# A change to a kernel

A Trainium2 kernel in raw Bass. Each change is traced through the code before it is run; then its result is given, and at the end why.

## The inputs

From the reference program:

~~~python
kernel_name = 'mk_xattn_ffn_d2_seqx_r8_66b887'
~~~

The reference program's inputs, by name, type and shape:

~~~text
x: float32 [4, 256, 512]
ctx_4096: float32 [4, 1601, 512]
L0_xattn_Wq: float32 [512, 512]
L0_xattn_bq: float32 [512]
L0_xattn_Wk: float32 [512, 512]
L0_xattn_bk: float32 [512]
L0_ffn_w_up: float32 [2048, 512]
L0_ffn_w_down: float32 [512, 2048]
L1_xattn_Wq: float32 [512, 4096]
L1_xattn_Wk: float32 [512, 512]
L1_xattn_Wv: float32 [512, 512]
L1_xattn_Wo: float32 [4096, 512]
L1_ffn_base_W: float32 [512, 512]
L1_ffn_gate_W: float32 [28, 512]
L1_ffn_lora_A: float32 [28, 8, 512]
L1_ffn_lora_B: float32 [28, 512, 8]
~~~

## The kernel

This version passes the check below. Parts that the changes do not touch are left out, as marked.

~~~python
import concourse.bass as bass
from concourse import mybir
from contextlib import ExitStack
import math
fp32 = mybir.dt.float32
fp16 = mybir.dt.float16
bf16 = mybir.dt.bfloat16
u32 = mybir.dt.uint32
ALU = mybir.AluOpType
ACT = mybir.ActivationFunctionType
AX = mybir.AxisListType
NB = 4
NTOK = 256
QT = NTOK // 128
NT = NB * QT
D = 512
DC = D // 128
NC = 1601
# ... lines 19 to 23 left out
KVH = 4
GRP = 8
HD = 128
NK = NTOK + NC
KT1 = -(-NK // 128)
NCP = NC + NC % 2
NKP = NTOK + NCP
# ... lines 31 to 34 left out
SX = 64.0
SW = 1024.0
SQ = 512.0
SP_ = 4096.0
def banks(n):
    return [(o, min(512, n - o)) for o in range(0, n, 512)]
CUT0 = banks(NC)
def mm3(nc, out, a, b, start, stop):
    nc.tensor.matmul(out, a[0], b[0], start=start, stop=False)
    nc.tensor.matmul(out, a[0], b[1], start=False, stop=False)
    return nc.tensor.matmul(out, a[1], b[0], start=False, stop=stop)
class Chain:
    def __init__(self, eng, sem, base=0):
        self.eng, self.sem, self.base, self.n = eng, sem, base, 0
    def __call__(self, ins):
        self.n += 1
        ins.then_inc(self.sem, 1)
        self.eng.wait_ge(self.sem, self.base + self.n)
# ... lines 53 to 58 left out
        last = row_moments(nc, K, n)
    chain(last)
    for n in range(NT):
        last = nc.vector.bn_aggr(mv[:, n, :], K["st"][:, n, :])
# ... lines 63 to 73 left out
def build(nc, x, ctx4, Wq0, bq0, Wk0, bk0, Wup, Wdn, Wq1, Wk1, Wv1, Wo1, baseW, gateW, loraA, loraB, out):
    k_scr = nc.dram_tensor("k_scr", (NB, KVH, 128, 2 * NCP), fp16, kind="Internal").ap()
    v_scr = nc.dram_tensor("v_scr", (NB, KVH, 128, KT0 * 2 * HD), fp16, kind="Internal").ap()
# ... lines 77 to 81 left out
        ps = keep.enter_context(nc.psum_tensor("ps", [128, 8, 512], fp32))
        K = {
            "id32": sbk("id32", [128, 128], fp32),
            "id16": sbk("id16", [128, 128], fp16),
            "x": sbk("x_all", [128, NT, D], fp32),
            "wk": sbk("wk_split", [128, 2, DC, 512], fp16),
            "wv": sbk("wv_split", [128, 2, DC, 512], fp16),
# ... lines 89 to 114 left out
def prepare(nc, ps, K, M, x, ctx4, Wq0, bq0, Wk0, bk0, Wk1, Wv1):
    with ExitStack() as c:
        def sb(name, shape, dt):
            return c.enter_context(nc.sbuf_tensor(name, shape, dt))
        def sem(name):
            return c.enter_context(nc.semaphore(name))
# ... lines 121 to 200 left out
def attention0(nc, ps, K, M, ctx4, Wq1, Wo1, Wup, Wdn, k_scr, v_scr, wq_scr, wo_scr):
    with ExitStack() as c:
        def sb(name, shape, dt):
            return c.enter_context(nc.sbuf_tensor(name, shape, dt))
        def sem(name):
            return c.enter_context(nc.semaphore("a_" + name))
# ... lines 207 to 210 left out
        pT = sb("probT0", [128, 2, KT0, 128], fp16)
# ... lines 212 to 216 left out
        qT = sb("qT0", [128, 2, DC, NTOK], fp16)
# ... lines 218 to 222 left out
        mx = sb("mx0", [128, QT, 8], fp32)
        rs = sb("rs0", [128, QT, 4], fp32)
# ... lines 225 to 239 left out
        NP = 16
# ... lines 241 to 246 left out
        xln_ready, chain_s = sem("xln_ready"), sem("chain")
        q_hi, q_lo = sem("q_hi"), sem("q_lo")
        s_ready, s_free, bias_ready = sem("s_ready"), sem("s_free"), sem("bias_ready")
# ... lines 250 to 306 left out
        def _(act):
# ... lines 308 to 313 left out
            def natural_hi(kt):
                nc.scalar.activation(nat[0:rows(kt), 0, kt, :], raw[0:rows(kt), kt, :], ACT.Copy,
                                     scale=SX).then_inc(nat_hi, 1)
# ... lines 317 to 322 left out
            def weights_hi(b, i):
                if i:
                    store_piece(b, i - 1)
                if i + 1 < NP:
                    load_piece(b, i + 1)
                act.wait_ge(w_loaded[i % 2], 16 * (b * (NP // 2) + i // 2 + 1))
                act.wait_ge(w_stored[i % 2], 16 * (b * (NP // 2) + i // 2 + 1))
                nc.scalar.activation(wspl[:, i % 2, 0, :], wraw[:, i % 2, :], ACT.Copy, scale=SW).then_inc(w_hi, 1)
            def exps(b, q, some):
                if some[0] == 0:
                    act.wait_ge(bias_ready, b * QT + q + 1)
                for j in some:
                    o, w = CUT0[j]
                    nc.scalar.activation(prob[:, o:o + w], ps[:, j, 0:w], ACT.Exp, bias=mx[:, q, 6:7],
                                         scale=1.0 / (SQ * SX), accum_out=rs[:, q, j:j + 1]).then_inc(s_free, 1)
            def keys_hi(b, h, some=range(4)):
                if some[0] == 0:
                    act.wait_ge(k_stored[h % 2], 16 * (2 * b + h // 2 + 1))
                for j in some:
                    o, w = CUT0[j]
                    act.wait_ge(p_ready, p_at(b, "k", h, j))
                    nc.scalar.activation(kst[:, h % 2, 0, o:o + w], pbank(pj["k", h, j])[:, 0:w], ACT.Copy,
                                         scale=1.0 / SW).then_inc(p_hi, 1)
# ... lines 346 to 359 left out
            with act.Fori(0, NB) as b:
# ... lines 361 to 370 left out
                for q in range(QT):
                    act.wait_ge(t_ready, t_at(b, "ln", q))
                    nc.scalar.activation(xT[:, 0, :, q * 128:(q + 1) * 128],
                                         tbank(tj["ln", q]).rearrange("p (c n) -> p c n", c=DC), ACT.Copy,
                                         scale=SX).then_inc(t_hi, 1)
                keys_hi(b, 0)
                for i in range(DC):
                    n = pj["q", i]
                    act.wait_ge(p_ready, p_at(b, "q", i))
                    nc.scalar.activation(q32[:, i, :], pbank(n)[:, 0:NTOK], ACT.Identity, bias=M["qb"][:, i:i + 1],
                                         scale=SQ / math.sqrt(D) / (SX * SW)).then_inc(p_free[n % 2], 1)
# ... lines 382 to 404 left out
        def _(dve):
            def lo(dst, src, scale, hi, done):
                nc.vector.scalar_tensor_tensor(dst, src, scale, hi, ALU.mult, ALU.subtract).then_inc(done, 1)
            def bias(b, q, h, chain):
# ... lines 409 to 433 left out
            def weights_lo(b, i):
                dve.wait_ge(w_hi, b * NP + i + 1)
                lo(wspl[:, i % 2, 1, :], wraw[:, i % 2, :], SW, wspl[:, i % 2, 0, :], w_lo)
# ... lines 437 to 445 left out
            def row_sum(b, q, chain):
                dve.wait_ge(s_free, 4 * (b * QT + q + 1) + 4)
                chain(nc.vector.reduce_sum(mx[:, q, 7:8], rs[:, q, :], AX.X))
                chain(nc.vector.reciprocal(mx[:, q, 7:8], mx[:, q, 7:8]))
                chain(nc.vector.tensor_scalar(mx[:, q, 7:8], mx[:, q, 7:8], 1.0 / (SP_ * SX), None, ALU.mult))
# ... lines 451 to 523 left out
        def _(pe):
# ... lines 525 to 536 left out
            def scores(b, q, some=range(4)):
                for j in some:
                    o, w = CUT0[j]
                    pe.wait_ge(s_free, 4 * (b * QT + q) + j + 1)
                    for i in range(DC):
                        last = mm3(nc, ps[:, j, 0:w], [qT[:, s, i, q * 128:(q + 1) * 128] for s in range(2)],
                                   [ctT[:, s, i, o:o + w] for s in range(2)], i == 0, i == DC - 1)
                if j == 3:
                    last.then_inc(s_ready, 1)
            def keys(b, h):
# ... lines 547 to 552 left out
            def turn(b, q, groups):
                for g in groups:
                    if g == 0:
                        pe.wait_ge(s_free, 4 * (b * QT + q + 1) + 4)
                    out = t_take(b, "p", q, g)
                    for kt in range(4 * g, min(4 * g + 4, KT0)):
                        o = (kt - 4 * g) * 128
                        last = nc.tensor.transpose(out[0:rows(kt), o:o + 128], prob[:, kt * 128:kt * 128 + rows(kt)],
                                                   K["id32"][:, :])
                    last.then_inc(t_ready, 1)
            def attend(b, q):
                out = p_take(b, "pv", q)
                n = tj["p", q, NG - 1]
                pe.wait_ge(t_free[n % 2], b * (TJ // 2) + n // 2 + 2)
                n = tj["p", q, NG - 2]
                pe.wait_ge(t_free[n % 2], b * (TJ // 2) + n // 2 + 2)
                for kt in range(KT0):
                    r = rows(kt)
                    last = mm3(nc, out, [pT[0:r, s, kt, :] for s in range(2)], [nat[0:r, s, kt, :] for s in range(2)],
                               kt == 0, kt == KT0 - 1)
                last.then_inc(p_ready, 1)
# ... lines 574 to 629 left out
def ffn0(nc, ps, K, Wup, Wdn):
    with ExitStack() as c:
        def sb(name, shape, dt):
            return c.enter_context(nc.sbuf_tensor(name, shape, dt))
        def sem(name):
            return c.enter_context(nc.semaphore("f_" + name))
# ... lines 636 to 643 left out
        with ExitStack() as w:
# ... lines 645 to 714 left out
            def _(act):
                n = 0
                for t in range(NWT):
                    for i in range(DC):
                        act.wait_ge(tr_s, n + 1)
                        nc.scalar.activation(upT[:, i, t * 512:(t + 1) * 512], ps[:, n % 4, 0:256].bitcast(bf16),
                                             ACT.Copy, scale=-1.0).then_inc(ev_s, 1)
                        n += 1
                for t in range(NWT):
                    for i in range(FC // 4):
                        act.wait_ge(tr_s, n + 1)
                        nc.scalar.activation(dnT[:, 4 * i:4 * i + 4, t * 128:(t + 1) * 128],
                                             ps[:, n % 4, 0:256].bitcast(bf16).rearrange("p (f n) -> p f n", f=4),
                                             ACT.Copy, scale=-1.0).then_inc(ev_s, 1)
# ... lines 729 to 737 left out
        unit = sb("unit", [128, QT], fp32)
        sh = sb("shf", [128, QT, 4], fp32)
        (chain_s, xq_ready, xt_ready, xt_done, up_ready, relu_done,
         hb_ready, ht_ready, ht_done, dn_ready, dn_done, unit_ready) = (sem(n) for n in (
# ... lines 742 to 747 left out
        def _(pe):
            pe.sem_inc(xt_done, 1)
            pe.sem_inc(dn_done, 1)
            pe.sem_inc(ht_done, 2)
            pe.sem_inc(relu_done, 4)
# ... lines 753 to 796 left out
        def _(act):
            def tokens(n, q):
                act.wait_ge(xt_ready, n + 1)
                nc.scalar.activation(xqT[:, q].rearrange("p c n -> p (c n)"), ps[:, 6, 0:256].bitcast(bf16),
                                     ACT.Copy).then_inc(xt_done, 1)
            def relu(n, q):
                act.wait_ge(unit_ready, n + 1)
                for j in range(4):
                    act.wait_ge(up_ready, 4 * n + j + 1)
                    nc.scalar.activation(hr[:, q, j * 512:(j + 1) * 512], ps[:, j, :], ACT.Relu,
                                         scale=unit[:, q:q + 1]).then_inc(relu_done, 1)
            def hidden(n):
                for g in range(4):
                    act.wait_ge(ht_ready, 4 * n + g + 1)
                    nc.scalar.activation(hT[:, 4 * g:4 * g + 4, :].rearrange("p t n -> p (t n)"),
                                         ps[:, 4 + g % 2, 0:256].bitcast(bf16), ACT.Copy).then_inc(ht_done, 1)
# ... lines 813 to 827 left out
        def _(dve):
# ... lines 829 to 833 left out
            def quantised_tokens(b, chain):
# ... lines 835 to 840 left out
                for q in range(QT):
# ... lines 842 to 847 left out
                    chain(nc.vector.tensor_scalar(xln[:, q, :], xln[:, q, :], sx[:, q, 1:2], MAGIC, ALU.mult, ALU.add))
                    nc.vector.tensor_scalar(xq[:, q, :], xln[:, q, :], MAGIC, 127.0, ALU.subtract,
                                            ALU.min).then_inc(xq_ready, 1)
            def quantised_hidden(n, q, chain, first=False):
                if not first:
# ... lines 853 to 855 left out
                chain(nc.vector.tensor_tensor_reduce(out=hq[:, :], in0=hr[:, q, :], in1=hr[:, q, :], scale=1.0, scalar=0.0,
                                                     op0=ALU.mult, op1=ALU.max, accum_out=sh[:, q, 0:1]))
                chain(nc.vector.tensor_scalar(sh[:, q, 0:1], sh[:, q, 0:1], sh[:, q, 3:4], None, ALU.max))
                chain(nc.vector.reciprocal(sh[:, q, 1:2], sh[:, q, 0:1]))
                chain(nc.vector.tensor_scalar(sh[:, q, 1:2], sh[:, q, 1:2], 127.0, None, ALU.mult))
                nc.vector.tensor_scalar(sh[:, q, 2:3], sh[:, q, 0:1], tot[:, 1, 1:2], 1.0 / 127.0, ALU.mult, ALU.mult)
                chain(nc.vector.tensor_scalar(hq[:, :], hq[:, :], sh[:, q, 1:2], MAGIC, ALU.mult, ALU.add))
                nc.vector.tensor_scalar(hb[:, q, :], hq[:, :], MAGIC, 127.0, ALU.subtract, ALU.min).then_inc(hb_ready, 1)
            def result(n, q):
                dve.wait_ge(dn_ready, n + 1)
                nc.vector.scalar_tensor_tensor(xs(n), ps[:, 7, :], sh[:, q, 2:3], xs(n), ALU.mult,
                                               ALU.add).then_inc(dn_done, 1)
            def body(b, more):
                chain = Chain(dve, chain_s, b * CHF + CHX + CHH)
                if more:
                    quantised_tokens(b + 1, chain)
                quantised_hidden(b * QT + 1, 1, chain)
                if more:
                    unit_of(1)
                result(b * QT, 0)
                if more:
                    quantised_hidden(b * QT + 2, 0, chain)
                result(b * QT + 1, 1)
                assert chain.n == (CHF if more else CHH), chain.n
            chain = Chain(dve, chain_s)
            quantised_tokens(0, chain)
            unit_of(1)
            quantised_hidden(0, 0, chain, first=True)
            with dve.Fori(0, NB - 1) as b:
                body(b, True)
            body(NB - 1, False)
# ... lines 887 to 900 stand in the diff
        def sem(name):
            return c.enter_context(nc.semaphore("c_" + name))
# ... lines 903 to 910 stand in the diff
            sp.dma_start(wq[:, :, :, :, :].rearrange("p i c s n -> p (i c) (s n)"),
                         wq_scr[bass.ds(kv, 1)].rearrange("a i p n -> p (a i) n")).then_inc(wq_loaded, 16)
        def load_wo(sp, kv):
            sp.dma_start(wo[:, :, :, :].rearrange("p i s n -> p i (s n)"),
                         wo_scr[bass.ds(kv, 1)].rearrange("a i p n -> p (a i) n")).then_inc(wo_loaded, 16)
        def load_keys(sp, kv, b):
            sp.dma_start(kb[:, b % 2, :, NTOK:NKP],
# ... lines 918 to 924 stand in the diff
            load_keys(sp, 0, 0)
            load_values(sp, 0, 0)
# ... lines 927 to 959 stand in the diff
                    rest(i * 2 + e, e, True)
            rest(NU - 2, 0, True)
# ... lines 962 to 1125 stand in the diff
                nc.vector.scalar_tensor_tensor(xs, ps[:, WB + q, :], 1.0 / (SX * SW), xs, ALU.mult,
# ... lines 1127 to 1203 stand in the diff
            def query(u, h):
                tok = tokens(u)
# ... lines 1206 to 1259 stand in the diff
                    if h == 0:
                        pe.wait_ge(wo_taken, u * QT + q + 1)
                    last = mm3(nc, ps[:, WB + q, :], [oT[:, h % 2, s, q * 128:(q + 1) * 128] for s in range(2)],
                               [wo[:, h, s, :] for s in range(2)], h == 0, h == GRP - 1)
                    if h == GRP - 1:
                        last.then_inc(wo_ready, 1)
            def step(u, e, h, lags, more):
                G = u * GRP + h
                pe.wait_ge(q_lo, G + 1)
                if h == 0:
# ... lines 1270 to 1344 stand in the diff
            return c.enter_context(nc.sbuf_tensor(name + tag, shape, dt))
        def sem(name):
            return c.enter_context(nc.semaphore(tag + "n_" + name))
        xln = sb("xlnn", [128, NT, D], fp32)
        stats = stats_tiles(sb, "n")
        mv, ve, yh = stats
        var_ready, pow_ready, chain_s, xln_ready, t_ready, t_hi, t_lo = (
            sem(n) for n in ("var_ready", "pow_ready", "chain", "xln_ready", "t_ready", "t_hi", "t_lo"))
        block = c.enter_context(nc.Block())
        @block.sync
        def _(sp):
            loads(sp)
        @block.gpsimd
        def _(pool):
            pool.wait_ge(var_ready, 1)
            nc.gpsimd.tensor_tensor(yh[:, 0, :], ve[:, :], K["mhalf"][:, :], ALU.pow).then_inc(pow_ready, 1)
        @block.vector
        def _(dve):
            def low(n):
                dve.wait_ge(t_hi, n + 1)
                nc.vector.scalar_tensor_tensor(xT[:, 1, :, n * 128:(n + 1) * 128],
                                               ps[:, n % 4, :].rearrange("p (c n) -> p c n", c=DC), scale,
                                               xT[:, 0, :, n * 128:(n + 1) * 128], ALU.mult,
                                               ALU.subtract).then_inc(t_lo, 1)
            layer_norm_stats(nc, dve, Chain(dve, chain_s), K, stats, var_ready, pow_ready, range(NT))
            for n in range(NT):
                nc.vector.tensor_scalar(xln[:, n, :], K["x"][:, n, :], mv[:, n, 0:1], yh[:, 2, n:n + 1],
                                        ALU.subtract, ALU.mult).then_inc(xln_ready, 1)
                if n >= 3:
                    low(n - 3)
            for n in range(NT - 3, NT):
                low(n)
        @block.tensor
        def _(pe):
            for n in range(NT):
# ... lines 1380 to 1382 left out
                for i in range(DC):
                    last = nc.tensor.transpose(ps[:, n % 4, i * 128:(i + 1) * 128],
                                               xln[:, n, i * 128:(i + 1) * 128], K["id32"][:, :])
                last.then_inc(t_ready, 1)
        @block.scalar
        def _(act):
            for n in range(NT):
                act.wait_ge(t_ready, n + 1)
                nc.scalar.activation(xT[:, 0, :, n * 128:(n + 1) * 128],
                                     ps[:, n % 4, :].rearrange("p (c n) -> p c n", c=DC), ACT.Copy,
                                     scale=scale).then_inc(t_hi, 1)
def ffn1(nc, ps, K, baseW, gateW, loraA, loraB, out):
    GA = NE + NR
    HR = NR // 2
    with ExitStack() as c:
        def sb(name, shape, dt):
            return c.enter_context(nc.sbuf_tensor(name, shape, dt))
        def sem(name):
            return c.enter_context(nc.semaphore("d_" + name))
# ... lines 1402 to 1418 left out
        loaded = [sem(f"loaded{i}") for i in range(4)]
# ... lines 1420 to 1428 left out
        (iota_s, w_ready, w_hi, w_lo, ga_ready, ga_free, top_s, ex_ready, hg_ready, ht_ready, ht_hi, ht_lo,
         y_ready, y_free, chain_s) = (sem(n) for n in (
             "iota", "w_ready", "w_hi", "w_lo", "ga_ready", "ga_free", "top", "ex_ready", "hg_ready",
             "ht_ready", "ht_hi", "ht_lo", "y_ready", "y_free", "chain"))
        stored = [sem(f"stored{i}") for i in range(2)]
# ... lines 1434 to 1467 left out
                    nc.tensor.transpose(o[:, 0:NE], graw[:, i * 128:(i + 1) * 128], K["id32"][0:NE, 0:NE])
# ... lines 1469 to 1514 left out
        def _(act):
            for n, (dst, w, r) in enumerate(prep):
                act.wait_ge(w_ready, n + 1)
                nc.scalar.activation(dst[0], ps[0:r, n % 4, 0:w], ACT.Copy, scale=SW).then_inc(w_hi, 1)
            def exp_gap(n):
                act.wait_ge(top_s, n + 1)
                nc.scalar.activation(tf[:, n % 2, 3:4], tf[:, n % 2, 2:3], ACT.Exp).then_inc(ex_ready, 1)
            exp_gap(0)
            for n in range(NT):
                act.wait_ge(ht_ready, n + 1)
                nc.scalar.activation(hgT[:, n % 2, 0], ps[0:HR, n % 2, 0:256].rearrange("p (r n) -> p r n", r=2),
                                     ACT.Copy, scale=SX).then_inc(ht_hi, 1)
# ... lines 1527 to 1594 left out
~~~

## The check

Each version is built for the chip and then run in the instruction-level simulator with its race detector on. The run must end, and the outputs must be finite and agree with the reference within bounds. A version can fail by a data race, a semaphore race, a deadlock, NaN or inf, wrong values, a read of memory that it has not written, or a refusal by the build. The simulator fills memory that was never written with NaN and refuses most reads of bytes that still belong to an earlier tile. The race detector takes semaphore waits and drains, with what follows from them, as order. Queue order serves between TensorE's matmuls and transposes, except in the row-tile case below; on another engine it does not order a compute instruction's write after an earlier compute instruction's read, whatever the distance. It also counts as data races, when nothing orders them, two engines on one PSUM bank and 32-partition quadrant, reads included; two matmuls from different row tiles of one tiling mode into one bank and quadrant; and two Pool instructions in which different Q7 cores both read or both write the same 16 partitions, the cores being counted from each operand's start partition. A wait on an engine's compute instruction covers its earlier compute instructions. Most reads of SBUF or PSUM bytes last written under another tensor's name are refused, padding included.

## Change 1, to the kernel above

~~~diff
--- before.py
+++ after.py
@@ -887,14 +887,12 @@
 def attention1(nc, ps, K, k_scr, v_scr, wq_scr, wo_scr):
     NKA = KT1 * 128
     LAST = NK - (KT1 - 1) * 128
-    CHK = [(k, min(4, KT1 - k)) for k in range(0, KT1, 4)]
-    NCK = len(CHK)
+    CUT1 = banks(NK)
+    HALF = [(0, 1024), (1024, NK - 1024)]
     NU = KVH * NB
-    PAIR = [(k, min(2, KT1 - k)) for k in range(0, KT1, 2)]
-    NP = len(PAIR)
-    OB, WB = 4, 6
-    VW = 2 * HD + 2
-    OW = HD + 2
+    PV0 = 8
+    LEAD = 4
+    OB, QB, WB = 4, 5, 6
     with ExitStack() as c:
         def sb(name, shape, dt):
             return c.enter_context(nc.sbuf_tensor(name, shape, dt))
@@ -903,8 +901,8 @@
         xT = sb("xT1", [128, 2, DC, NB * NTOK], fp16)
         wq = sb("wq_s", [128, DC, 2, 2, 512], fp16)
         wo = sb("wo_s", [128, GRP, 2, 512], fp16)
-        kb = sb("keys", [128, 2, 2, NKA], fp16)
-        vb = sb("values", [128, 2, KT1, VW], fp16)
+        kb = sb("keys", [128, 2, 2, NKP], fp16)
+        vb = sb("values", [128, 2, KT1, 2 * HD], fp16)
         wq_loaded, wo_loaded = sem("wq_loaded"), sem("wo_loaded")
         k_loaded, v_loaded = [sem(f"k_loaded{e}") for e in range(2)], [sem(f"v_loaded{e}") for e in range(2)]
         def load_wq(sp, kv):
@@ -918,7 +916,7 @@
                          k_scr[b, bass.ds(kv, 1)].rearrange("h p (s n) -> p (h s) n", s=2)
                          ).then_inc(k_loaded[b % 2], 16)
         def load_values(sp, kv, b):
-            sp.dma_start(vb[:, b % 2, QT:KT1, 0:2 * HD], v_scr[b, bass.ds(kv, 1)].rearrange(
+            sp.dma_start(vb[:, b % 2, QT:KT1, :], v_scr[b, bass.ds(kv, 1)].rearrange(
                 "h p (t n) -> p (h t) n", t=KT0)).then_inc(v_loaded[b % 2], 16)
         def first_loads(sp):
             load_wq(sp, 0)
@@ -927,33 +925,25 @@
             load_wo(sp, 0)
         layer_norm_turned(nc, ps, K, xT, SX, "c", first_loads)
         qT = sb("qT1", [128, 2, 2, NTOK], fp16)
-        s32 = sb("scores", [128, 2, KT1, NTOK], fp32)
-        pT = sb("probT1", [128, 2, 2, KT1, NTOK], fp16)
-        acc = sb("acc", [128, 4, NTOK], fp32)
-        rm = sb("row_max", [128, NTOK], fp32)
-        mcol = sb("max_col", [128, QT], fp32)
-        mrow = sb("max_row", [128, NTOK], fp32)
-        rs = sb("rs1", [128, QT], fp32)
-        o32 = sb("o32", [128, QT, HD], fp32)
+        sc = sb("weights32", [128, QT, NK], fp32)
+        hl = sb("weights16", [128, QT, 2, NKA], fp16)
+        pT = sb("weightsT", [128, 2, 2 * KT1, NTOK], fp16)
+        mx = sb("row_max", [128, QT, 3], fp32)
+        rs = sb("row_sum", [128, QT, 4], fp32)
         oT = sb("oT", [128, 2, 2, NTOK], fp16)
-        lnp = sb("ln_p", [128, 1], fp32)
-        s_ready, s_copied, sub_done, e_done, h_done, lo_done = (
-            sem(n) for n in ("s_ready", "s_copied", "sub_done", "e_done", "h_done", "lo_done"))
-        q_ready, q_hi, q_lo, rm_ready, mt_ready, mc_ready, mb_ready, mb_done = (
-            sem(n) for n in ("q_ready", "q_hi", "q_lo", "rm_ready", "mt_ready", "mc_ready", "mb_ready", "mb_done"))
-        pv_done, o_done, ot_ready, ot_hi, ot_lo, chain_s = (
-            sem(n) for n in ("pv_done", "o_done", "ot_ready", "ot_hi", "ot_lo", "chain"))
-        l_ready, l_hi, l_lo, wo_ready, wo_taken, consts = (
-            sem(n) for n in ("l_ready", "l_hi", "l_lo", "wo_ready", "wo_taken", "consts"))
+        s_ready, nb_ready, e_done, r_ready, h_done, lo_done = (
+            sem(n) for n in ("s_ready", "nb_ready", "e_done", "r_ready", "h_done", "lo_done"))
+        t_done = [sem(f"t_done{q}") for q in range(QT)]
+        q_ready, q_hi, q_lo, l_ready, l_hi, l_lo = (
+            sem(n) for n in ("q_ready", "q_hi", "q_lo", "l_ready", "l_hi", "l_lo"))
+        pv_done, ot_hi, ot_lo, wo_ready, wo_taken, consts, chain_s = (
+            sem(n) for n in ("pv_done", "ot_hi", "ot_lo", "wo_ready", "wo_taken", "consts", "chain"))
         block = c.enter_context(nc.Block())
-        small = [ps[:, 3, 0:NTOK], ps[:, 5, 0:NTOK]]
-        def scores_of(j):
-            return ps[:, j % 3, 0:PAIR[j][1] * NTOK]
-        def tiles(t, k, n):
-            return t[:, k:k + n, :].rearrange("p t n -> p (t n)")
-        def chunk(t, g):
-            return tiles(t, *CHK[g])
-        def units(eng, first, rest):
+        small = ps[:, QB, 0:NTOK]
+        turned = ps[:, OB, 0:NTOK]
+        def scores_half(f):
+            return ps[:, 2 * f:2 * f + 2, :].rearrange("p b n -> p (b n)")[:, 0:HALF[f][1]]
+        def units(first, rest, eng):
             first()
             with eng.Fori(0, NU // 2 - 1) as i:
                 for e in range(2):
@@ -962,164 +952,121 @@
             rest(NU - 1, 1, False)
         @block.sync
         def _(sp):
-            def keys_and_values(u, kv, b):
-                sp.wait_ge(s_ready, u * (GRP * NP) + 1)
-                load_keys(sp, kv, b)
-                sp.wait_ge(pv_done, u * GRP + 2)
-                load_values(sp, kv, b)
-            with sp.Fori(0, KVH - 1) as kv:
-                for b in range(NB - 1):
-                    keys_and_values(kv * NB + b, kv, b + 1)
-                u = kv * NB + (NB - 1)
-                keys_and_values(u, kv + 1, 0)
-                sp.wait_ge(q_ready, (u + 1) * GRP)
-                load_wq(sp, kv + 1)
-                sp.wait_ge(wo_ready, (u + 1) * QT)
-                load_wo(sp, kv + 1)
-            for b in range(NB - 1):
-                keys_and_values((KVH - 1) * NB + b, KVH - 1, b + 1)
+            def turn(u, h, q):
+                G = u * GRP + h
+                sp.wait_ge(lo_done, G * QT + q + 3)
+                sp.wait_ge(pv_done, G + 1)
+                sp.dma_start_transpose(pT[:, h % 2, :, q * 128:(q + 1) * 128],
+                                       hl[:, q].rearrange("p s n -> p (s n)")).then_inc(t_done[q], 16)
+            def unit(kv, b, following):
+                u = kv * NB + b
+                for h in range(GRP):
+                    for q in range(QT):
+                        turn(u, h, q)
+                        if (h, q) == (1, 1) and b == 0 and kv:
+                            sp.wait_ge(wo_ready, u * QT)
+                            load_wo(sp, kv)
+                        if following is None:
+                            continue
+                        if (h, q) == (0, 0):
+                            sp.wait_ge(s_ready, u * (GRP * QT * 2) + 1)
+                            load_keys(sp, *following)
+                        if (h, q) == (2, 0):
+                            sp.wait_ge(pv_done, u * GRP + 2)
+                            load_values(sp, *following)
+                        if (h, q) == (5, 0) and b == NB - 1:
+                            sp.wait_ge(q_ready, (u + 1) * GRP)
+                            load_wq(sp, kv + 1)
+            for u in range(NU):
+                kv, b = u // NB, u % NB
+                following = ((u + 1) // NB, (u + 1) % NB) if u + 1 < NU else None
+                unit(kv, b, following)
         @block.gpsimd
         def _(pool):
-            nc.gpsimd.memset(kb[:, :, :, NKP:NKA], 0.0).then_inc(consts, 1)
-            nc.gpsimd.memset(vb[:, :, :, 2 * HD:VW], 1.0).then_inc(consts, 1)
-            nc.gpsimd.memset(lnp[:, :], math.log(SP_)).then_inc(consts, 1)
-            with pool.Fori(0, NU) as u:
-                for h in range(GRP):
-                    for g in range(NCK):
-                        pool.wait_ge(h_done, (u * GRP + h) * NCK + g + 1)
-                        nc.gpsimd.tensor_tensor(chunk(pT[:, h % 2, 1], g), chunk(s32[:, h % 2], g),
-                                                chunk(pT[:, h % 2, 0], g), ALU.subtract).then_inc(lo_done, 1)
+            nc.gpsimd.memset(hl[:, :, :, NK:NKA], 0.0).then_inc(consts, 1)
         @block.scalar
         def _(act):
             def query(G, h):
                 act.wait_ge(q_ready, G + 1)
-                nc.scalar.activation(qT[:, h % 2, 0, :], small[1], ACT.Copy,
+                nc.scalar.activation(qT[:, h % 2, 0, :], small, ACT.Copy,
                                      scale=SQ / math.sqrt(HD) / (SX * SW)).then_inc(q_hi, 1)
             def latent_keys(u, e):
                 act.wait_ge(l_ready, 2 * u + 1)
-                nc.scalar.activation(kb[:, e, 0, 0:NTOK], small[0], ACT.Copy,
-                                     scale=1.0 / SW).then_inc(l_hi, 1)
+                nc.scalar.activation(kb[:, e, 0, 0:NTOK], small, ACT.Copy, scale=1.0 / SW).then_inc(l_hi, 1)
             def latent_values(u, e):
                 act.wait_ge(l_ready, 2 * u + 2)
-                nc.scalar.activation(vb[:, e, 0:QT, HD:2 * HD], small[0].rearrange("p (t n) -> p t n", t=QT), ACT.Copy,
+                nc.scalar.activation(vb[:, e, 0:QT, HD:2 * HD], small.rearrange("p (t n) -> p t n", t=QT), ACT.Copy,
                                      scale=1.0 / SW).then_inc(l_hi, 1)
-            def copy(G, h, g):
-                for j in (2 * g, 2 * g + 1):
-                    act.wait_ge(s_ready, G * NP + j + 2)
-                    if j % 2 == 0:
-                        act.wait_ge(lo_done, G * NCK + g + 1)
-                    nc.scalar.activation(tiles(s32[:, h % 2], *PAIR[j]), scores_of(j), ACT.Copy).then_inc(s_copied, 1)
-            def exp(G, h, g):
-                act.wait_ge(sub_done, G * NCK + g + 1)
-                nc.scalar.activation(chunk(s32[:, h % 2], g), chunk(s32[:, h % 2], g), ACT.Exp, bias=lnp[:, 0:1],
-                                     scale=1.0 / (SQ * SX)).then_inc(e_done, 1)
-            def hi(G, h, g):
-                act.wait_ge(e_done, G * NCK + g + 1)
-                if g == 0:
-                    act.wait_ge(pv_done, G + 1)
-                nc.scalar.activation(chunk(pT[:, h % 2, 0], g), chunk(s32[:, h % 2], g), ACT.Copy).then_inc(h_done, 1)
+            def exps(G, q):
+                act.wait_ge(nb_ready, G * QT + q + 1)
+                act.wait_ge(lo_done, G * QT + q + 1)
+                for f, (o, w) in enumerate(HALF):
+                    nc.scalar.activation(sc[:, q, o:o + w], scores_half(f), ACT.Exp, bias=mx[:, q, 2:3],
+                                         scale=1.0 / (SQ * SX), accum_out=rs[:, q, f:f + 1]).then_inc(e_done, 1)
+            def weights_hi(G, q):
+                act.wait_ge(r_ready, G * QT + q + 1)
+                act.wait_ge(t_done[q], (G + 1) * 16)
+                nc.scalar.activation(hl[:, q, 0, 0:NK], sc[:, q, :], ACT.Copy, scale=rs[:, q, 3:4]).then_inc(h_done, 1)
             def turned_out(G, h):
-                act.wait_ge(ot_ready, G + 1)
-                nc.scalar.activation(oT[:, h % 2, 0, :], small[0], ACT.Copy).then_inc(ot_hi, 1)
-            def maxima(G):
-                act.wait_ge(mb_ready, G + 1)
-                nc.scalar.activation(mrow[:, :], small[1], ACT.Copy).then_inc(mb_done, 1)
+                act.wait_ge(pv_done, G + 3)
+                nc.scalar.activation(oT[:, h % 2, 0, :], turned, ACT.Copy, scale=1.0 / SP_).then_inc(ot_hi, 1)
             def step(u, e, h, lags, more):
                 G = u * GRP + h
-                copy(G, h, 0)
-                if lags >= 1:
-                    maxima(G - 1)
+                exps(G, 0)
+                if h < GRP - 1 or more:
+                    query(G + 1, h + 1)
+                weights_hi(G, 0)
+                exps(G, 1)
                 if lags >= 2:
-                    hi(G - 2, h - 2, 3)
-                if lags >= 1:
-                    exp(G - 1, h - 1, 0)
-                copy(G, h, 1)
-                if lags >= 1:
-                    exp(G - 1, h - 1, 1)
-                    hi(G - 1, h - 1, 0)
-                copy(G, h, 2)
+                    turned_out(G - 2, h)
+                if h == GRP - 3 and more:
+                    latent_keys(u + 1, 1 - e)
                 if h == GRP - 2 and more:
-                    latent_keys(u + 1, 1 - e)
-                if h == GRP - 1 and more:
                     latent_values(u + 1, 1 - e)
-                if lags >= 1:
-                    exp(G - 1, h - 1, 2)
-                copy(G, h, 3)
-                if lags >= 1:
-                    hi(G - 1, h - 1, 1)
-                    exp(G - 1, h - 1, 3)
-                    hi(G - 1, h - 1, 2)
-                if lags >= 2:
-                    turned_out(G - 2, h - 2)
-                if h < GRP - 2 or more:
-                    query(G + 2, h)
-            def finish(G, h):
-                hi(G - 1, h - 1, 3)
-                maxima(G)
-                for g in range(NCK):
-                    exp(G, h, g)
-                    hi(G, h, g)
-                turned_out(G - 1, h - 1)
-                turned_out(G, h)
+                weights_hi(G, 1)
             def first():
-                act.wait_ge(consts, 3)
+                act.wait_ge(consts, 1)
                 latent_keys(0, 0)
+                latent_values(0, 0)
                 query(0, 0)
-                latent_values(0, 0)
-                query(1, 1)
-                for h in range(3):
+                for h in range(LEAD):
                     step(0, 0, h, h, True)
             def rest(u, e, more):
-                for h in range(3, GRP):
-                    step(u, e, h, 3, more)
-                for h in range(3 if more else 0):
-                    step(u + 1, 1 - e, h, 3, True)
-            units(act, first, rest)
-            finish(NU * GRP - 1, GRP - 1)
+                for h in range(LEAD, GRP):
+                    step(u, e, h, LEAD, more)
+                for h in range(LEAD if more else 0):
+                    step(u + 1, 1 - e, h, LEAD, True)
+            units(first, rest, act)
+            G = NU * GRP
+            turned_out(G - 2, GRP - 2)
+            turned_out(G - 1, GRP - 1)
         @block.vector
         def _(dve):
-            CHN = 3 + 1
             def low(dst, src, scale, hi, wait, n, done):
                 dve.wait_ge(wait, n)
                 nc.vector.scalar_tensor_tensor(dst, src, scale, hi, ALU.mult, ALU.subtract).then_inc(done, 1)
             def query(G, h):
-                low(qT[:, h % 2, 1, :], small[1], SQ / math.sqrt(HD) / (SX * SW), qT[:, h % 2, 0, :], q_hi, G + 1, q_lo)
+                low(qT[:, h % 2, 1, :], small, SQ / math.sqrt(HD) / (SX * SW), qT[:, h % 2, 0, :], q_hi, G + 1, q_lo)
             def latent_keys(u, e):
-                low(kb[:, e, 1, 0:NTOK], small[0], 1.0 / SW, kb[:, e, 0, 0:NTOK], l_hi, 2 * u + 1, l_lo)
+                low(kb[:, e, 1, 0:NTOK], small, 1.0 / SW, kb[:, e, 0, 0:NTOK], l_hi, 2 * u + 1, l_lo)
             def latent_values(u, e):
-                low(vb[:, e, 0:QT, 0:HD], small[0].rearrange("p (t n) -> p t n", t=QT), 1.0 / SW, vb[:, e, 0:QT, HD:2 * HD],
+                low(vb[:, e, 0:QT, 0:HD], small.rearrange("p (t n) -> p t n", t=QT), 1.0 / SW, vb[:, e, 0:QT, HD:2 * HD],
                     l_hi, 2 * u + 2, l_lo)
             def turned_out(G, h):
-                low(oT[:, h % 2, 1, :], small[0], 1.0, oT[:, h % 2, 0, :], ot_hi, G + 1, ot_lo)
-            flat = acc[:, :, :].rearrange("p t n -> p (t n)")
-            def largest(G, h, g, chain):
-                sc = s32[:, h % 2]
-                dve.wait_ge(s_copied, G * NP + 2 * g + 4)
-                if g < NCK - 1:
-                    chain(nc.vector.tensor_tensor(flat, chunk(sc, 0) if g == 1 else flat, chunk(sc, g), ALU.max))
-                else:
-                    nc.vector.tensor_tensor(acc[:, 0:2, :], acc[:, 0:2, :], sc[:, KT1 - 3:KT1 - 1, :], ALU.max)
-                    chain(nc.vector.tensor_tensor(acc[0:LAST, 2, :], acc[0:LAST, 2, :], sc[0:LAST, KT1 - 1, :], ALU.max))
-            def partition_maxima():
-                nc.vector.tensor_reduce(rm[:, :], acc[:, :, :].rearrange("p t n -> p n t"), AX.X,
-                                        ALU.max).then_inc(rm_ready, 1)
-            def maxima(G):
-                dve.wait_ge(mt_ready, G + 1)
-                nc.vector.tensor_reduce(mcol[:, :], small[0].rearrange("p (q n) -> p q n", q=QT), AX.X,
-                                        ALU.max).then_inc(mc_ready, 1)
-            def sub(G, h, g):
-                t = s32[:, h % 2, CHK[g][0]:CHK[g][0] + CHK[g][1], :]
-                m = mrow[:, :].rearrange("p (a n) -> p a n", a=1).to_broadcast([128, CHK[g][1], NTOK])
-                if g == 0:
-                    dve.wait_ge(mb_done, G + 1)
-                nc.vector.tensor_tensor(t, t, m, ALU.subtract).then_inc(sub_done, 1)
-            def normalise(G, chain):
-                dve.wait_ge(pv_done, G + 3)
-                o = ps[:, OB, 0:QT * OW].rearrange("p (q n) -> p q n", q=QT)
-                chain(nc.vector.reciprocal(rs[:, :], o[:, :, HD]))
-                nc.vector.tensor_tensor(o32[:, :, :], o[:, :, 0:HD],
-                                        rs[:, :].rearrange("p (q a) -> p q a", a=1).to_broadcast([128, QT, HD]),
-                                        ALU.mult).then_inc(o_done, 1)
+                low(oT[:, h % 2, 1, :], turned, 1.0 / SP_, oT[:, h % 2, 0, :], ot_hi, G + 1, ot_lo)
+            def maxima(G, q, chain):
+                for f in range(2):
+                    dve.wait_ge(s_ready, (G * QT + q) * 2 + f + 1)
+                    last = nc.vector.reduce_max(mx[:, q, f:f + 1], scores_half(f), AX.X)
+                chain(last)
+                nc.vector.tensor_scalar(mx[:, q, 2:3], mx[:, q, 0:1], mx[:, q, 1:2], -1.0 / (SQ * SX), ALU.max,
+                                        ALU.mult).then_inc(nb_ready, 1)
+            def row_sum(G, q, chain):
+                dve.wait_ge(e_done, (G * QT + q) * 2 + 4)
+                chain(nc.vector.tensor_scalar(rs[:, q, 2:3], rs[:, q, 0:1], rs[:, q, 1:2], 1.0 / SP_, ALU.add, ALU.mult))
+                nc.vector.reciprocal(rs[:, q, 3:4], rs[:, q, 2:3]).then_inc(r_ready, 1)
+            def weights_lo(t, q):
+                low(hl[:, q, 1, 0:NK], sc[:, q, :], rs[:, q, 3:4], hl[:, q, 0, 0:NK], h_done, t + 1, lo_done)
             def output(u, q):
                 dve.wait_ge(wo_ready, u * QT + q + 1)
                 xs = K["x"][:, bass.ds(u % NB * QT + q, 1), :].rearrange("p a d -> p (a d)")
@@ -1127,77 +1074,66 @@
                                                ALU.add).then_inc(wo_taken, 1)
             def step(u, e, h, lags, more):
                 G = u * GRP + h
-                chain = Chain(dve, chain_s, G * CHN - min(lags, 2))
+                chain = Chain(dve, chain_s, G * QT * 2)
+                maxima(G, 0, chain)
                 if lags >= 1:
-                    maxima(G - 1)
-                    sub(G - 1, h - 1, 0)
-                    sub(G - 1, h - 1, 1)
-                largest(G, h, 1, chain)
-                if lags >= 1:
-                    sub(G - 1, h - 1, 2)
-                    sub(G - 1, h - 1, 3)
-                largest(G, h, 2, chain)
+                    weights_lo(G * QT - 1, 1)
+                row_sum(G, 0, chain)
+                if h < GRP - 1 or more:
+                    query(G + 1, h + 1)
+                if h == 3 and lags >= LEAD:
+                    output(u - 1, 1)
+                maxima(G, 1, chain)
+                weights_lo(G * QT, 0)
+                row_sum(G, 1, chain)
+                if lags >= 2:
+                    turned_out(G - 2, h)
+                if h == GRP - 3 and more:
+                    latent_keys(u + 1, 1 - e)
                 if h == GRP - 2 and more:
-                    latent_keys(u + 1, 1 - e)
-                if h == GRP - 1 and more:
                     latent_values(u + 1, 1 - e)
-                if lags >= 2:
-                    normalise(G - 2, chain)
-                largest(G, h, 3, chain)
-                partition_maxima()
-                if h == 2 and lags >= 3:
+                if h == 2 and lags >= LEAD:
                     output(u - 1, 0)
-                if lags >= 2:
-                    turned_out(G - 2, h - 2)
-                if h < GRP - 2 or more:
-                    query(G + 2, h)
-                if h == 2 and lags >= 3:
-                    output(u - 1, 1)
             def first():
                 latent_keys(0, 0)
+                latent_values(0, 0)
                 query(0, 0)
-                latent_values(0, 0)
-                query(1, 1)
-                for h in range(3):
+                for h in range(LEAD):
                     step(0, 0, h, h, True)
             def rest(u, e, more):
-                for h in range(3, GRP):
-                    step(u, e, h, 3, more)
-                for h in range(3 if more else 0):
-                    step(u + 1, 1 - e, h, 3, True)
-            units(dve, first, rest)
+                for h in range(LEAD, GRP):
+                    step(u, e, h, LEAD, more)
+                for h in range(LEAD if more else 0):
+                    step(u + 1, 1 - e, h, LEAD, True)
+            units(first, rest, dve)
             G = NU * GRP
-            chain = Chain(dve, chain_s, G * CHN - 2)
-            maxima(G - 1)
-            for g in range(NCK):
-                sub(G - 1, GRP - 1, g)
+            weights_lo(G * QT - 1, 1)
             for n in (2, 1):
-                normalise(G - n, chain)
                 turned_out(G - n, GRP - n)
             for q in range(QT):
                 output(NU - 1, q)
         @block.tensor
         def _(pe):
-            pe.sem_inc(s_ready, 1)
-            pe.sem_inc(s_copied, 2)
-            pe.sem_inc(lo_done, 2 * NCK)
+            pe.sem_inc(e_done, 2)
+            pe.sem_inc(lo_done, 2)
             pe.sem_inc(pv_done, 2)
-            pe.sem_inc(o_done, 1)
-            pe.sem_inc(ot_lo, 2)
+            pe.sem_inc(ot_lo, 1)
             pe.sem_inc(wo_taken, QT)
+            for s in t_done:
+                pe.sem_inc(s, 16)
             def tokens(u):
                 return [xT[:, s, :, bass.ds(u % NB * NTOK, NTOK)] for s in range(2)]
             def latent_keys(u):
                 kv, tok = u // NB, tokens(u)
                 for i in range(DC):
-                    last = mm3(nc, small[0], [K["wk"][:, s, i, bass.ds(kv * HD, HD)] for s in range(2)],
+                    last = mm3(nc, small, [K["wk"][:, s, i, bass.ds(kv * HD, HD)] for s in range(2)],
                                [tok[s][:, i, :] for s in range(2)], i == 0, i == DC - 1)
                 last.then_inc(l_ready, 1)
             def latent_values(u):
                 kv = u // NB
                 for q in range(QT):
                     for i in range(DC):
-                        last = mm3(nc, small[0][:, q * 128:(q + 1) * 128],
+                        last = mm3(nc, small[:, q * 128:(q + 1) * 128],
                                    [xT[:, s, i, bass.ds(u % NB * NTOK + q * 128, 128)] for s in range(2)],
                                    [K["wv"][:, s, i, bass.ds(kv * HD, HD)] for s in range(2)], i == 0, i == DC - 1)
                 last.then_inc(l_ready, 1)
@@ -1206,54 +1142,30 @@
                 if h == 0:
                     pe.wait_ge(wq_loaded, (u // NB + 1) * 16)
                 for i in range(DC):
-                    last = mm3(nc, small[1], [wq[:, i, h // 4, s, h % 4 * HD:(h % 4 + 1) * HD] for s in range(2)],
+                    last = mm3(nc, small, [wq[:, i, h // 4, s, h % 4 * HD:(h % 4 + 1) * HD] for s in range(2)],
                                [tok[s][:, i, :] for s in range(2)], i == 0, i == DC - 1)
                 last.then_inc(q_ready, 1)
-            def scores(u, e, h, j):
-                n = (u * GRP + h) * NP + j
-                pe.wait_ge(s_copied, n + 1 if j < 2 else n)
-                k0, w = PAIR[j]
-                for kt in range(k0, k0 + w):
-                    last = mm3(nc, scores_of(j)[:, (kt - k0) * NTOK:(kt - k0 + 1) * NTOK],
-                               [kb[:, e, s, kt * 128:(kt + 1) * 128] for s in range(2)],
-                               [qT[:, h % 2, s, :] for s in range(2)], True, True)
-                last.then_inc(s_ready, 1)
-            def attend(G, e, h, g):
-                pe.wait_ge(lo_done, (G + 2) * NCK + g + 1)
-                if g == 0:
-                    pe.wait_ge(o_done, G + 1)
-                k0, n = CHK[g]
-                for kt in range(k0, k0 + n):
+            def scores(u, e, h, q):
+                for f in range(2):
+                    pe.wait_ge(e_done, ((u * GRP + h) * QT + q) * 2 + f + 1)
+                    for j in (2 * f, 2 * f + 1):
+                        o, w = CUT1[j]
+                        last = mm3(nc, ps[:, j, 0:w], [qT[:, h % 2, s, q * 128:(q + 1) * 128] for s in range(2)],
+                                   [kb[:, e, s, o:o + w] for s in range(2)], True, True)
+                    last.then_inc(s_ready, 1)
+            def attend(G, e, h, tiles):
+                for kt in tiles:
+                    if kt == 0:
+                        for q in range(QT):
+                            pe.wait_ge(t_done[q], (G + 2) * 16)
+                        pe.wait_ge(ot_lo, G + 1)
                     r = 128 if kt < KT1 - 1 else LAST
-                    for q in range(QT):
-                        o = ps[:, OB, q * OW:(q + 1) * OW]
-                        p = [pT[0:r, h % 2, s, kt, q * 128:(q + 1) * 128] for s in range(2)]
-                        nc.tensor.matmul(o, p[0], vb[0:r, e, kt, HD:VW], start=(kt == 0 and q == 0), stop=False)
-                        nc.tensor.matmul(o[:, 0:HD], p[0], vb[0:r, e, kt, 0:HD], start=False, stop=False)
-                        last = nc.tensor.matmul(o, p[1], vb[0:r, e, kt, HD:VW], start=False, stop=(kt == KT1 - 1 and q == QT - 1))
-                if g == NCK - 1:
+                    v = [vb[0:r, e, kt, HD:2 * HD], vb[0:r, e, kt, 0:HD]]
+                    last = mm3(nc, turned, v, [pT[0:r, h % 2, s * KT1 + kt, :] for s in range(2)], kt == 0, kt == KT1 - 1)
+                if kt == KT1 - 1:
                     last.then_inc(pv_done, 1)
-            def turn_maxima(G):
-                pe.wait_ge(rm_ready, G + 1)
-                pe.wait_ge(ot_lo, G + 1)
-                for q in range(QT):
-                    last = nc.tensor.transpose(small[0][:, q * 128:(q + 1) * 128], rm[:, q * 128:(q + 1) * 128],
-                                               K["id32"][:, :])
-                last.then_inc(mt_ready, 1)
-            def spread_maxima(G):
-                pe.wait_ge(mc_ready, G + 1)
-                for q in range(QT):
-                    last = nc.tensor.transpose(small[1][:, q * 128:(q + 1) * 128],
-                                               mcol[:, q:q + 1].to_broadcast([128, 128]), K["id32"][:, :])
-                last.then_inc(mb_ready, 1)
-            def turn_out(G):
-                pe.wait_ge(o_done, G + 2)
-                pe.wait_ge(mc_ready, G + 2)
-                for q in range(QT):
-                    last = nc.tensor.transpose(small[0][:, q * 128:(q + 1) * 128], o32[:, q, :], K["id32"][:, :])
-                last.then_inc(ot_ready, 1)
             def project(u, h):
-                pe.wait_ge(ot_lo, u * GRP + h + 3)
+                pe.wait_ge(ot_lo, u * GRP + h + 2)
                 if h == 0:
                     pe.wait_ge(wo_loaded, (u // NB + 1) * 16)
                 for q in range(QT):
@@ -1270,75 +1182,49 @@
                     pe.wait_ge(l_lo, 2 * u + 1)
                     pe.wait_ge(k_loaded[e], (u // 2 + 1) * 16)
                 scores(u, e, h, 0)
-                if lags >= 1:
-                    turn_maxima(G - 1)
+                if h < GRP - 1 or more:
+                    if h == GRP - 2:
+                        pe.wait_ge(l_lo, 2 * u + 3)
+                    if h == GRP - 1:
+                        pe.wait_ge(l_lo, 2 * u + 4)
+                    query(u if h < GRP - 1 else u + 1, (h + 1) % GRP)
+                behind = e if h >= 2 else 1 - e
+                if lags >= 2:
+                    if h == 2:
+                        pe.wait_ge(l_lo, 2 * u + 2)
+                        pe.wait_ge(v_loaded[e], (u // 2 + 1) * 16)
+                    attend(G - 2, behind, (h - 2) % GRP, range(PV0))
                 scores(u, e, h, 1)
-                if lags >= 1:
-                    if h < GRP - 1 or more:
-                        pe.wait_ge(q_lo, G + 2)
-                    spread_maxima(G - 1)
-                for g in range(NCK):
-                    if g:
-                        scores(u, e, h, 2 * g)
-                        scores(u, e, h, 2 * g + 1)
-                    if lags >= 2:
-                        if h == 2 and g == 0:
-                            pe.wait_ge(l_lo, 2 * u + 2)
-                            pe.wait_ge(v_loaded[e], (u // 2 + 1) * 16)
-                        attend(G - 2, e if h >= 2 else 1 - e, h - 2, g)
-                    if g == 1 and h >= GRP - 2 and more:
-                        pe.wait_ge(mc_ready, G)
-                        if h == GRP - 2:
-                            latent_keys(u + 1)
-                        else:
-                            latent_values(u + 1)
+                if lags >= 2:
+                    attend(G - 2, behind, (h - 2) % GRP, range(PV0, KT1))
+                if h in (GRP - 3, GRP - 2) and more:
+                    pe.wait_ge(q_lo, G + 2)
+                    if h == GRP - 3:
+                        latent_keys(u + 1)
+                    else:
+                        latent_values(u + 1)
                 if lags >= 3:
                     project(u if h >= 3 else u - 1, (h - 3) % GRP)
-                if h == GRP - 2 and more:
-                    pe.wait_ge(l_lo, 2 * u + 3)
-                if h == GRP - 1 and more:
-                    pe.wait_ge(l_lo, 2 * u + 4)
-                if lags >= 2:
-                    turn_out(G - 2)
-                if h < GRP - 2 or more:
-                    if lags >= 1:
-                        pe.wait_ge(mb_done, G)
-                    else:
-                        pe.wait_ge(q_lo, 2)
-                    query(u if h < GRP - 2 else u + 1, (h + 2) % GRP)
             def first():
-                pe.wait_ge(consts, 3)
+                pe.wait_ge(consts, 1)
                 latent_keys(0)
-                query(0, 0)
                 pe.wait_ge(l_lo, 1)
                 latent_values(0)
-                pe.wait_ge(q_lo, 1)
-                query(0, 1)
                 pe.wait_ge(l_lo, 2)
-                for h in range(3):
+                query(0, 0)
+                for h in range(LEAD):
                     step(0, 0, h, h, True)
             def rest(u, e, more):
-                for h in range(3, GRP):
-                    step(u, e, h, 3, more)
-                for h in range(3 if more else 0):
-                    step(u + 1, 1 - e, h, 3, True)
-            units(pe, first, rest)
-            G = NU * GRP - 1
-            turn_maxima(G)
-            spread_maxima(G)
-            for g in range(NCK):
-                attend(G - 1, 1, GRP - 2, g)
+                for h in range(LEAD, GRP):
+                    step(u, e, h, LEAD, more)
+                for h in range(LEAD if more else 0):
+                    step(u + 1, 1 - e, h, LEAD, True)
+            units(first, rest, pe)
+            G = NU * GRP
             project(NU - 1, GRP - 3)
-            turn_out(G - 1)
-            for g in range(NCK):
-                attend(G, 1, GRP - 1, g)
-            project(NU - 1, GRP - 2)
-            pe.wait_ge(ot_lo, G + 2)
-            pe.wait_ge(o_done, G + 2)
-            for q in range(QT):
-                last = nc.tensor.transpose(small[0][:, q * 128:(q + 1) * 128], o32[:, q, :], K["id32"][:, :])
-            last.then_inc(ot_ready, 1)
-            project(NU - 1, GRP - 1)
+            for n in (2, 1):
+                attend(G - n, 1, GRP - n, range(KT1))
+                project(NU - 1, GRP - n)
 def layer_norm_turned(nc, ps, K, xT, scale, tag, loads):
     with ExitStack() as c:
         def sb(name, shape, dt):
~~~

### Trace

1. The hunks in order, all inside `attention1`.
 - Constants: `CHK`, `PAIR`, `VW`, `OW` go. `CUT1`, `HALF`, `PV0 = 8`, `LEAD = 4`, `OB, QB, WB = 4, 5, 6` come.
 - `kb` narrows to `NKP`, and `vb` loses its ones columns. `load_values` now fills the full width.
 - Buffers: `sc`, `hl`, `pT`, `mx` and `rs` replace `s32`, `acc`, `rm`, `mrow` and others. The semaphore set is new, including `t_done[q]`.
 - sync: fully unrolled, with a DMA transpose `hl` to `pT` per head and q, and loads interleaved.
 - gpsimd: only one memset of the `hl` tail.
 - scalar: exp from PSUM, hi weights, output evacuation.
 - vector: row maxima, row sums, low parts, residual output.
 - tensor: scores with tokens on partitions, banks 0-3; attend into bank 4; query and latents in bank 5; project in 6 and 7.

2. Shapes. NK = 1857, KT1 = 15, NKA = 1920, LAST = 65, NKP = 1858. `CUT1` = (0,512), (512,512), (1024,512), (1536,321). `HALF` = (0,1024), (1024,833). Half 1 reads bank 2 whole and 321 columns of bank 3, exactly what the matmuls write. The Trainium skill lets one instruction read several PSUM banks. Key tiles 0-1 are latents and 2-14 are context; 1601 - 12*128 = 65 rows agrees with LAST.

3. Space. The old `s32` was 30720 bytes; the new `sc` plus `hl` is 14856 + 15360, and `acc`, `mrow` and `o32` vanish. `pT` stays at 30720. The total shrinks.

4. Are the padded columns read unwritten? The transpose reads all 3840 columns of `hl[:, q]`. Columns 1857:1920 of both halves come from `nc.gpsimd.memset(hl[:, :, :, NK:NKA], 0.0)`. ACT waits `consts` 1 before anything; `h_done`, then `lo_done`, carry that to sync. `kb` is read only to column 1857. Both close.

5. Scores against exps. PE waits `e_done` at `((u*GRP+h)*QT+q)*2+f+1`, with 2 preset. Tile 0 needs 1 and 2, which are there. Tile 1, f=0 needs 3: exp f=0 of tile 0. The last tile, 255, f=1 needs 512, which is exp f=1 of tile 254. DVE reads the same banks, but exps wait `nb_ready`, issued after both maxima. So no two engines meet in a bank.

6. Small vectors. `rs[:, q, 0:2]` is rewritten by exps(G+1,q), after ACT saw `r_ready` of (G,q). `rs[:, q, 3:4]` is read by `weights_lo`; its rewrite follows exps(G+1,q), which waited `lo_done` at (G+1)*2+q+1, i.e. that very low with 2 preset. `mx` columns are rewritten after an `s_ready` that descends from ACT having passed `nb_ready`. The chain takes 4 per step (two maxima, two row sums), and the base is `G * QT * 2`. The read of `rs[:, q, 3:4]` in `weights_lo` on its own engine goes through `h_done` after `r_ready`.

7. `hl` and the transposes. `weights_hi(G,q)` waits `t_done[q]` at (G+1)*16: 16 preset plus G transposes. The low part follows `h_done`. `turn` waits `lo_done` G*2+q+3, i.e. its own low. Can two transposes of one q be in flight and mix counts? Turn G+1 needs a low that needs the hi that waited for turn G in full, so never. The Trainium skill wants a DMA semaphore at 0 at first use, while `t_done` starts at 16. The kernel's own `w_stored` wait of 16 before piece 0 is split suggests a similar preset, but the line is hidden. Arithmetically, the first wait of 16 can be met only by PE's single increment, and every later threshold is a whole multiple reached with nothing else in flight.

8. Transpose legality. It is 2-byte, issued from sync, with 128 partitions and an SBUF destination; offsets q*256 and 7680 bytes are multiples of 32. The bases depend on the allocator's alignment (`kb` is 14864 bytes, not a multiple of 32), which is not shown. All printed transposes share one stream. Block index `s * KT1 + kt` matches column s*1920 + kt*128.

9. `pT` reuse. `turn` G waits `pv_done` G+1, with 2 preset, so attend(G-2), the last reader of that parity, is done. Attend(G) waits `t_done` (G+2)*16 and `ot_lo` G+1, which means output G-1 has left bank 4. The split around `PV0` leaves the group in bank 4 open while banks 0-3 are written; no other start touches bank 4.

10. Bank 5. Step G opens with `q_lo` G+1, then query(G+1). Latents at h 5 and 6 wait `q_lo` G+2. The next query waits `l_lo` 2u+3 at h=6 and 2u+4 at h=7. In `first`, l_lo 1 and 2 separate the three groups. Each writer has a closing wait.

11. Does sync block the others? At (1,1), b=0, kv>0 it waits `wo_ready` u*2, given by project(u-1,7) in PE step (u,2). That step needs t_done of head 0 and `e_done` up to (u,2,0). ACT's `weights_hi(2,0)` needs turn(1,0), issued; `weights_hi(1,1)` needs turn(0,1), issued. It proceeds. At (5,0), b=3 it waits `q_ready` (u+1)*8, from query(u,7) in step (u,6). That needs scores(6,0), hence exps(5,1), and `l_lo` 2u+3 from step 5, whose attend takes head 3, already turned. No cycle.

12. Loads. Keys for u+1 follow `s_ready` u*32+1, past all scores of u-1. Values follow `pv_done` u*8+2, past all attends of u-1. `load_wo` follows project(u-1,7), and project(u,0) waits `wo_loaded`. `load_wq` follows the last query of kv. All close.

13. Outputs. DVE output(u-1,0) at h=2 waits for project(u-1,7) of the same step, whose `ot_lo` u*8+1 was met in step (u,1). Output(u-1,1) comes at h=3 before `maxima(G,1)`; PE's project(u,0) at that step's end waits `wo_taken` 2u+2. No circle. `oT[h%2]` is rewritten after pv_done(G'), and project(G'-2) precedes attend(G') on PE.

14. Tail. Step 127 ends with project(124). Then project 125, attend 126, project 126, attend 127, project 127; ACT and DVE evacuate 126 and 127 in the same order. DVE first does `weights_lo(255)`, which lets turn(127,1) go.

15. Values. Weights are SP_/sum, at most 4096, in fp16 hi plus lo. Bank 4 holds SP_*SX*o, the evacuation multiplies by 1/SP_, and the output by 1/(SX*SW). The bias is minus the maximum over the same scale. `v` is [hi, lo], matching where latents put them.

16. Weighing. No fault was met. The riskiest new access is the transpose from `hl` into `pT`, closed by `sp.wait_ge(lo_done, G * QT + q + 3)`, `sp.wait_ge(pv_done, G + 1)` and the `t_done` waits. What remains open is the alignment and shape rules of that instruction in the builder. The forecast is a pass.

Verdict before the run: it passes the check (chance of passing: 82 in 100).

### Result

The version deadlocked.

~~~text
DeadlockException: Deadlock detected!
simulate(): machine quiescent with 42 timeline(s) still parked — deadlock:
  core 0 I-10669: parked on SemWait { wait: SyncWait { sync_type: semaphore, id: 211, ant_name: Some("c_l_lo"), wait_mode: sem_ge_imm, wait_value: Some(33), wait_reg: None }, receive_overhead_ns: 29 }
  core 0 I-10965: parked on SemWait { wait: SyncWait { sync_type: semaphore, id: 96, ant_name: Some("barrier_Pool_Activation_PE_DVE_SP_gather"), wait_mode: sem_ge_imm, wait_value: Some(4), wait_reg: None }, receive_overhead_ns: 8 }
  core 0 I-4666: parked on SemWait { wait: SyncWait { sync_type: semaphore, id: 203, ant_name: Some("c_lo_done"), wait_mode: sem_ge_imm, wait_value: Some(255), wait_reg: None }, receive_overhead_ns: 0 }
  core 0 I-5441: parked on SemWait { wait: SyncWait { sync_type: semaphore, id: 206, ant_name: Some("c_q_ready"), wait_mode: sem_ge_imm, wait_value: Some(128), wait_reg: None }, receive_overhead_ns: 8 }
  core 
~~~

## Trying a fix

The wait for 33 on `c_l_lo` is PE's `pe.wait_ge(l_lo, 2 * u + 3)` at u = 15, h = 6. Each unit's latents raise `l_lo` by two, so sixteen units end at 32. Because `more` is False in the last unit, nothing builds latents for unit 16. The change nested this wait under `if h < GRP - 1 or more:`, which is true at h = 6, and dropped the old `and more`. PE therefore never issues query 127. ACT waits for `q_ready` 128 in `query(127, 7)`, before `weights_hi(126, 0)`, so sync's `turn` stays at `lo_done` 126*2+0+3 = 255. The message is cut after that. The repair must restore `and more` there; the wait at h = 7 is reached only with `more`, and ACT and DVE already guard their latents.

~~~diff
--- before.py
+++ after.py
@@ -1184,5 +1184,5 @@
                 scores(u, e, h, 0)
                 if h < GRP - 1 or more:
-                    if h == GRP - 2:
+                    if h == GRP - 2 and more:
                         pe.wait_ge(l_lo, 2 * u + 3)
                     if h == GRP - 1:
~~~

With the guard, PE issues query 127 in the last unit after `q_lo` G+1, which already frees bank 5 from query 126, so no order is lost. Earlier units keep their wait. The tail counts agree: 258 on `lo_done`, 129*16 on each `t_done`, 130 on `pv_done`, 129 on `ot_lo`. What remains is a fault that the stop hid, in the values or in the code after attention, which the change leaves alone. A pass is likely. Chance of passing: 85 in 100.

The patched version passed the check.

The run confirms the cause: with one guard mended the program ends and its outputs agree. That is a cure, since the dropped wait had no latents to wait for in the last unit; units with a successor keep theirs. No part of the change is given up. `t_done` still starts at 16, against the rule that step 7 names, and the passing run does not settle whether a chip accepts that. The patched version was not run on a chip.

## Why change 1 failed

The rule comes from the code and the message: a wait above every value its semaphore can reach never ends. A wait may therefore run only where the increments that its threshold needs are issued as well.

Before the change, the line `if h == GRP - 2 and more:` kept the PE wait under the condition that also guards the latents. The query's own guard, `h < GRP - 1 or more`, is wider, and cannot stand in for it.

In the last unit nothing writes bank 5 between the queries of heads 6 and 7, so the wait guards nothing there. On a chip the same wait would never be satisfied, so the kernel would hang too (not run).

The trace in hindsight. Step 10 went wrong: "The next query waits `l_lo` 2u+3 at h=6 and 2u+4 at h=7", closed with "Each writer has a closing wait." It assumed that the latents at h = 5 and 6 always run, although they are under `and more`. The last unit, u = 15, was never put into `2 * u + 3`.

Step 11 holds for the two sync waits that it follows, since both occur only in units with a successor, but it did not look at the last unit. Step 14 began the tail after step 127, a step that PE never reaches. The counts in steps 5, 6, 7 and 9 hold on recount. The alignment left open in step 8 concerns a transpose the repair leaves alone, and the patched version passed the check.

To carry over. When a software-pipelined loop is rescheduled, evaluate every wait in the final `more=False` trip and compare its threshold with the total number of increments. Take particular care where an outer `h < GRP - 1 or more` admits a wait whose producer is guarded by `and more`.
